# A change to a kernel

A Trainium2 kernel in Tile for eight cores. Each change is traced through the code before it is run; then its result is given, and at the end why.

## The reference

~~~python
import numpy as np
import jax
import jax.numpy as jnp
def _softmax(x, axis=-1):
    return jax.nn.softmax(x, axis=axis)
def _gelu(x):
    return jax.nn.gelu(x, approximate=True)
def _silu(x):
    return jax.nn.silu(x)
def _sigmoid(x):
    return jax.nn.sigmoid(x)
def _layernorm(x, axis=-1, eps=1e-05):
    m = jnp.mean(x, axis=axis, keepdims=True)
    v = jnp.var(x, axis=axis, keepdims=True)
    return (x - m) / jnp.sqrt(v + eps)
def _scatter_add(tgt, idx, src, axis=0):
    return tgt.at[idx].add(src)
def _segment_sum(src, seg, n):
    return jax.ops.segment_sum(src, seg, n)
kernel_name = 'mk_adj_resnorm_d1_adj_r2_240e25'
def setup_float32(seed: int=0):
    np.random.seed(seed)
    _w = jnp.asarray
    def _rec_inputs():
        import jax
        import jax.numpy as jnp
        _gk = jax.random.key(0)
        x = -0.0002928 + 1 * jax.random.normal(jax.random.fold_in(_gk, 1), (3327, 512), jnp.float32)
        _w = (1.0 + jnp.arange(3327, dtype=jnp.float32)) ** (-0.5)
        _w = _w / _w.mean()
        _pij = jnp.clip(0.00120228 * _w[:, None] * _w[None, :], 0.0, 1.0)
        _a = jax.random.uniform(jax.random.fold_in(_gk, 2), (3327, 3327)) < _pij
        _af = _a.astype(jnp.float32)
        adj = _af
        return (x, adj)
    x, adj = _rec_inputs()
    def _L0_gnn_setup():
        import jax, jax.numpy as jnp
        import numpy as np
        import math
        SENT_DIM = 512
        N_SENT = 2048
        key = jax.random.key(0)
        ks = jax.random.split(key, 8)
        D = SENT_DIM
        s = 1.0 / math.sqrt(D)
        return {'sent_embed': jax.random.normal(ks[0], (N_SENT, D), dtype=jnp.float32), 'adj_tensor': jax.random.randint(ks[1], (N_SENT, N_SENT), 0, 2).astype(jnp.float32), 'W_q': jax.random.uniform(ks[2], (D, D), jnp.float32, -s, s), 'b_q': jax.random.uniform(ks[3], (D,), jnp.float32, -s, s), 'W_k': jax.random.uniform(ks[4], (D, D), jnp.float32, -s, s), 'b_k': jax.random.uniform(ks[5], (D,), jnp.float32, -s, s), 'W_v': jax.random.uniform(ks[6], (D, D), jnp.float32, -s, s), 'b_v': jax.random.uniform(ks[7], (D,), jnp.float32, -s, s)}
    _L0_gnn_all = _L0_gnn_setup()
    _L0_gnn_in = {k: v for k, v in _L0_gnn_all.items() if k in ('W_q', 'b_q', 'W_k', 'b_k', 'W_v', 'b_v')}
    del _L0_gnn_all
    return {'x': x, 'adj': adj, 'L0_gnn_W_q': _L0_gnn_in['W_q'], 'L0_gnn_b_q': _L0_gnn_in['b_q'], 'L0_gnn_W_k': _L0_gnn_in['W_k'], 'L0_gnn_b_k': _L0_gnn_in['b_k'], 'L0_gnn_W_v': _L0_gnn_in['W_v'], 'L0_gnn_b_v': _L0_gnn_in['b_v']}
def reference_float32(x, adj, L0_gnn_W_q, L0_gnn_b_q, L0_gnn_W_k, L0_gnn_b_k, L0_gnn_W_v, L0_gnn_b_v):
    import jax
    import jax.numpy as jnp
    def _L0_gnn_ref(sent_embed, adj_tensor, W_q, b_q, W_k, b_k, W_v, b_v):
        import jax, jax.numpy as jnp
        import numpy as np
        import math
        SENT_DIM = 512
        N_SENT = 2048
        q = sent_embed @ W_q.T + b_q
        k = sent_embed @ W_k.T + b_k
        v = sent_embed @ W_v.T + b_v
        scale = 1.0 / math.sqrt(sent_embed.shape[-1])
        z = scale * (q @ k.T)
        spare_z = z * adj_tensor
        spare_z = jnp.where(spare_z == 0.0, jnp.asarray(-10000.0, spare_z.dtype), spare_z)
        attn = jax.nn.softmax(spare_z, axis=1)
        out = attn @ v
        return jax.nn.relu(out)
    x = _layernorm(x + _L0_gnn_ref(x, adj, L0_gnn_W_q, L0_gnn_b_q, L0_gnn_W_k, L0_gnn_b_k, L0_gnn_W_v, L0_gnn_b_v), axis=-1)
    return x
_drawn_inputs = setup_float32
def setup_float32(seed=0):
    import zlib
    import numpy as np
    out = dict(_drawn_inputs(seed))
    spreads = {}
    factors = {'L0_gnn_b_q': 28.826, 'L0_gnn_b_k': 64.0, 'L0_gnn_b_v': 3.276}
    for name, (base, spread) in spreads.items():
        noise = np.random.default_rng([zlib.crc32(name.encode()), seed]).standard_normal(out[name].shape)
        drawn = base * np.exp(spread * noise) if base else spread * noise
        out[name] = jnp.asarray(drawn.astype(out[name].dtype))
    for name, factor in factors.items():
        out[name] = (out[name] * factor).astype(out[name].dtype)
    return out
def setup_inputs():
    return {k: jnp.asarray(v).astype(jnp.bfloat16) for k, v in setup_float32(0).items()}
def reference(**inputs):
    out = reference_float32(**{k: v.astype(jnp.float32) for k, v in inputs.items()})
    return jax.tree.map(lambda v: v.astype(jnp.bfloat16), out)
~~~

## The kernel

This version passes the check below.

~~~python
import math
from concourse import mybir
import concourse.bass as bass
from concourse.libnrt import PhysicalAddress, get_dma_mask_from_physical, logical_to_physical_core_id
from concourse.masks import make_identity
F = mybir.dt.float32
B = mybir.dt.bfloat16
A = mybir.AluOpType
AF = mybir.ActivationFunctionType
AX = mybir.AxisListType
N = 3327
D = 512
R = 416
NT = 26
SCALE = 1.0 / math.sqrt(D)
NEG = -10000.0
DEP = mybir.DependencyInfo(mybir.DependencyClass.Sync, mybir.DependencyReason.DATA)
LOW = -3.0e38
def input_shard_spec():
    return {}
def kernel(tc, ins, outs):
    nc = tc.nc
    x, adj, out = ins["x"], ins["adj"], outs[0]
    wq, bq = ins["L0_gnn_W_q"], ins["L0_gnn_b_q"]
    wk, bk = ins["L0_gnn_W_k"], ins["L0_gnn_b_k"]
    wv, bv = ins["L0_gnn_W_v"], ins["L0_gnn_b_v"]
    groups = [list(range(8))]
    PS = bass.MemoryType.PSUM
    with (
        tc.tile_pool(name="const", bufs=1) as cp,
        tc.tile_pool(name="work", bufs=2) as wp,
        tc.tile_pool(name="ps_s", bufs=2, space=PS) as ps_s,
        tc.tile_pool(name="ps_t", bufs=2, space=PS) as ps_t,
        tc.tile_pool(name="ps_a", bufs=1, space=PS) as ps_a,
        tc.tile_pool(name="ps_m", bufs=1, space=PS) as ps_m,
        tc.manual_schedule(engines={
            mybir.EngineType.PE, mybir.EngineType.Pool, mybir.EngineType.DVE, mybir.EngineType.Activation,
        }),
    ):
        ident = cp.tile([128, 128], B, name="ident")
        make_identity(nc, ident[:])
        warm = cp.tile([128, 512], B, name="warm")
        nc.vector.memset(warm[:], 0.0)
        identf = cp.tile([128, 128], F, name="identf")
        ef = cp.tile([128, 32], F, name="ef")
        eb = cp.tile([128, 32], B, name="eb")
        ef4 = cp.tile([128, 4, 32], F, name="ef4")
        ones_b = cp.tile([1, 128], B, name="ones_b")
        one_f = cp.tile([1, 1], F, name="one_f")
        halfneg = cp.tile([128, 1], F, name="halfneg")
        nc.vector.tensor_copy(out=identf[:], in_=ident[:])
        nc.vector.tensor_reduce(
            out=ef[:], in_=identf[:].rearrange("p (g i) -> p i g", g=4), axis=AX.X, op=A.add
        )
        nc.vector.tensor_copy(out=eb[:], in_=ef[:])
        nc.gpsimd.tensor_copy(out=ef4[:], in_=ef[:, None, :].to_broadcast([128, 4, 32]))
        nc.vector.memset(ones_b[:], 1.0)
        nc.vector.memset(one_f[:], 1.0)
        nc.vector.memset(halfneg[:], -0.5)
        wqk = cp.tile([128, 8, D], B, name="wqk")
        wq_sb, wk_sb = wqk[:, 0:4, :], wqk[:, 4:8, :]
        wv_sb = cp.tile([128, 4, D], B, name="wv_sb")
        bq_sb = cp.tile([128, 4], B, name="bq_sb")
        bk_sb = cp.tile([128, 4], B, name="bk_sb")
        bv_sb = cp.tile([1, D], B, name="bv_sb")
        wqv = wq.rearrange("(p c) d -> p c d", c=4)
        nc.scalar.dma_start(out=wq_sb[:, 0:2], in_=wqv[:, 0:2])
        nc.scalar.dma_start(out=bq_sb[:], in_=bq.rearrange("(p c) -> p c", c=4))
        nc.scalar.dma_start(out=bk_sb[:], in_=bk.rearrange("(p c) -> p c", c=4))
        pid = nc.sync.partition_id()
        r0 = nc.sync.snap(pid * R)
        r3 = nc.s_assert_within(
            nc.sync.snap(r0 + 384 - pid // 7), 383, N - 32,
            skip_runtime_bounds_check_because="the core index is at most 7, and at 7 the row is 3295",
        )
        x_own = cp.tile([128, 3, D], B, name="x_own")
        x_own3 = cp.tile([32, D], B, name="x_own3")
        nc.sync.dma_start(
            out=x_own[:], in_=x[bass.ds(r0, 384), :].rearrange("(t p) d -> p t d", p=128)
        )
        nc.sync.dma_start(out=x_own3[:], in_=x[bass.ds(r3, 32), :])
        nc.sync.dma_start(out=wq_sb[:, 2:4], in_=wqv[:, 2:4])
        nc.sync.dma_start(out=wk_sb, in_=wk.rearrange("(p c) d -> p c d", c=4))
        nc.sync.dma_start(out=bv_sb[:], in_=bv.rearrange("(o d) -> o d", o=1))
        adj_t = [cp.tile([128, 8 * R], B, name=f"adj{t}") for t in range(3)]
        adj3 = cp.tile([128, 2 * R], B, name="adj3")
        x_sb = cp.tile([128, NT, D], B, name="x_sb")
        x_rem = cp.tile([64, 4, D], B, name="x_rem")
        pw = ps_m.tile([128, 512], F, name="misc")
        for k in range(7):
            nc.tensor.matmul(pw[:], lhsT=warm[:, 0:128], rhs=warm[:], start=True, stop=True)
        xA = cp.tile([128, 4, 8, 256], B, name="xA")
        xB = cp.tile([128, 4, 8, 160], B, name="xB")
        with tc.collective(replica_groups=groups, shared_outs=[xA[:], xB[:]], sems=2) as cc:
            bqf = cp.tile([128, 4], F, name="bqf")
            nc.vector.tensor_copy(out=bqf[:], in_=bq_sb[:])
            def bank(i):
                if i < 2:
                    return ps_t.tile([128, 8, 128], B, name="pt")
                if i < 4:
                    return ps_s.tile([128, 8, 256], B, name="s")
                return ps_m.tile([128, 8, 128], B, name="misc") if i == 4 else ps_a.tile([128, 8, 128], B, name="ax")
            wqT = cp.tile([128, 4, 4, 128], B, name="wqT")
            xoT = cp.tile([128, 4, R], B, name="xoT")
            def wq_T(c, i, eng):
                pt = bank(i)
                for d in range(4):
                    nc.tensor.transpose(pt[:, d, :], wq_sb[:, c, d * 128 : (d + 1) * 128], ident[:])
                eng(out=wqT[:, :, c, :], in_=pt[:, 0:4, :])
            def xo_T(t, i, eng):
                w = 128 if t < 3 else 32
                src = x_own[:, t, :] if t < 3 else x_own3[:]
                pt = bank(i)
                for c in range(4):
                    nc.tensor.transpose(
                        pt[:, c, 0:w], src[:, c * 128 : (c + 1) * 128], ident[0:w, 0:w]
                    )
                return eng(out=xoT[:, :, t * 128 : t * 128 + w], in_=pt[:, 0:4, 0:w])
            act, dve = nc.scalar.copy, nc.vector.tensor_copy
            wq_T(0, 0, dve)
            wq_T(1, 1, act)
            xo_T(0, 2, dve)
            xo_T(1, 3, act)
            xo_T(2, 4, dve)
            own = xo_T(3, 5, dve)
            wq_T(2, 0, act)
            wq_T(3, 1, dve)
            adj0 = nc.sync.dma_start(out=adj_t[0][:, 0:N], in_=adj[bass.ds(r0, 128), :])
            tc.add_manual_dep(adj0.ins, own.ins.name, DEP, reason="the all-gather goes first")
            q_sb = cp.tile([128, 4, R], B, name="q_sb")
            for e in range(4):
                if e == 0:
                    pq = ps_m.tile([128, 512], F, name="misc")
                elif e == 1:
                    pq = ps_a.tile([128, 512], F, name="ax")
                else:
                    pq = ps_t.tile([128, 512], F, name="pt")
                for d in range(4):
                    nc.tensor.matmul(
                        pq[:, 0:R], lhsT=wqT[:, d, e, :], rhs=xoT[:, d, :], start=(d == 0), stop=(d == 3)
                    )
                if e % 2 == 0:
                    gate_b = nc.scalar.activation(
                        out=q_sb[:, e, :], in_=pq[:, 0:R], func=AF.Identity, bias=bqf[:, e : e + 1], scale=1.0
                    )
                else:
                    nc.vector.tensor_scalar_add(
                        out=q_sb[:, e, :], in0=pq[:, 0:R], scalar1=bqf[:, e : e + 1]
                    )
            qo3r = cp.tile([128, 4, 128], B, name="qo3r")
            nc.vector.tensor_copy(
                out=qo3r[:].rearrange("p c (g i) -> p c g i", g=4),
                in_=q_sb[:, :, None, 384:416].to_broadcast([128, 4, 4, 32]),
            )
            i0 = cc.remote_dma_broadcast_einops(
                xA[:], xoT[:, :, 0:256], remote_sem=cc.sems[0], repeat="R p c i -> S p c R i"
            )
            i1 = cc.remote_dma_broadcast_einops(
                xB[:], xoT[:, :, 256:416], remote_sem=cc.sems[1], repeat="R p c i -> S p c R i"
            )
            tc.add_manual_dep(
                cc.last_trigger.ins, gate_b.ins.name, DEP, reason="the first adjacency tile goes first"
            )
            cc.wait_inc(cc.sems[0], i0, acquire=[xA[:]])
            cc.wait_inc(cc.sems[1], i1, acquire=[xB[:]])
        qT = cp.tile([128, 4, R], B, name="qT")
        c_sb = cp.tile([128, 4], F, name="c_sb")
        def qk_mm(pq, h):
            for c in range(4):
                for k in range(2):
                    m = 2 * h + k
                    nc.tensor.matmul(
                        pq[k][:, 0:R], lhsT=wk_sb[:, c, m * 128 : (m + 1) * 128], rhs=q_sb[:, c, :],
                        start=(c == 0), stop=(c == 3),
                    )
            nc.vector.tensor_scalar_mul(out=qT[:, 2 * h + 1, :], in0=pq[1][:, 0:R], scalar1=SCALE)
            return nc.scalar.mul(out=qT[:, 2 * h, :], in_=pq[0][:, 0:R], mul=SCALE)
        late_gate = qk_mm([ps_s.tile([128, 2, 512], F, name="s")[:, 0, :] for _ in range(2)], 0)
        pc = ps_m.tile([128, 512], F, name="misc")
        for t in range(4):
            for c in range(4):
                lhs = q_sb[:, c, t * 128 : (t + 1) * 128] if t < 3 else qo3r[:, c, :]
                nc.tensor.matmul(
                    pc[:, t : t + 1], lhsT=lhs, rhs=bk_sb[:, c : c + 1], start=(c == 0), stop=(c == 3)
                )
        nc.vector.tensor_scalar_mul(out=c_sb[:], in0=pc[:, 0:4], scalar1=SCALE)
        qk_mm([ps_t.tile([128, 512], F, name="pt") for _ in range(2)], 1)
        def late(**kw):
            d = nc.sync.dma_start(**kw)
            tc.add_manual_dep(d.ins, late_gate.ins.name, DEP, reason="the all-gather goes first")
        xr = x[0:2912, :].rearrange("(r i) d -> i r d", i=R)
        xA_sb = x_sb[:, 0:16, :].rearrange("p (r t) d -> p t r d", t=2)
        late(out=wv_sb[:], in_=wv.rearrange("(c p) d -> p c d", p=128))
        late(out=adj_t[1][:, 0:N], in_=adj[bass.ds(r0 + 128, 128), :])
        for t in range(2):
            late(out=xA_sb[:, t, 0:4, :], in_=xr[128 * t : 128 * t + 128, 0:4])
        for t in range(2):
            late(out=xA_sb[:, t, 4:7, :], in_=xr[128 * t : 128 * t + 128, 4:7])
        late(out=x_sb[:, 14:16, :], in_=x[2912:3168, :].rearrange("(t p) d -> p t d", p=128))
        late(out=x_sb[:, 16:23, :], in_=xr[256:384])
        late(out=x_sb[:, 23, :], in_=x[3168:3296, :])
        for r in range(8):
            n = 32 if r < 7 else 31
            rows = x[R * r + 384 : R * r + 384 + n, :]
            late(out=x_sb[32 * (r % 4) : 32 * (r % 4) + n, 24 + r // 4, :], in_=rows)
        late(out=adj_t[2][:, 0:N], in_=adj[bass.ds(r0 + 256, 128), :])
        for r in range(8):
            n = 32 if r < 7 else 31
            rows = x[R * r + 384 : R * r + 384 + n, :]
            late(out=x_rem[32 * (r % 2) : 32 * (r % 2) + n, r // 2, :], in_=rows)
        nc.vector.memset(adj3[96:128, 2 * R - 1 : 2 * R], 0.0)
        for g in range(4):
            n = 2 * R if g < 3 else 2 * R - 1
            late(
                out=adj3[32 * g : 32 * g + 32, 0:n],
                in_=adj[bass.ds(r3, 32), 2 * R * g : 2 * R * g + n],
            )
        xBr = cp.tile([128, 4, 8, 32], B, name="xBr")
        nc.gpsimd.tensor_copy(out=xBr[:, :, 0:7, :], in_=xB[:, :, 0:7, 128:160])
        nc.gpsimd.tensor_copy(out=xBr[:, :, 7, 0:31], in_=xB[:, :, 7, 129:160])
        nc.gpsimd.memset(xBr[:, :, 7, 31:32], 0.0)
        wvT = cp.tile([128, 4, D], B, name="wvT")
        def wvT_half(h):
            pt = ps_m.tile([128, 8, 128], B, name="misc")
            for k in range(2):
                for c in range(4):
                    nc.tensor.transpose(
                        pt[:, 4 * k + c, :], wv_sb[:, 2 * h + k, c * 128 : (c + 1) * 128], ident[:]
                    )
            return pt
        def wvT_out(h, pt):
            nc.scalar.copy(
                out=wvT[:, :, 256 * h : 256 * h + 256].rearrange("p c (k e) -> p k c e", k=2),
                in_=pt[:].rearrange("p (k c) e -> p k c e", k=2),
            )
        CH = [(0, 1024), (1024, 2048), (2048, 3072), (3072, N)]
        def columns(c, k, b):
            if k < 2:
                r = 4 * k + 2 * b
                return xA[:, c, r : r + 2, :].rearrange("p r i -> p (r i)"), 512
            if k == 2:
                return xB[:, c, 4 * b : 4 * b + 4, 0:128], 512
            return xBr[:, c, :, :].rearrange("p r i -> p (r i)")[:, 0:255], 255
        def adj_view(a, k):
            v = a[:].rearrange("p (r i) -> p r i", i=R)
            if k < 2:
                return v[:, 4 * k : 4 * k + 4, 0:256], 256
            if k == 2:
                return v[:, :, 256:384], 128
            return None, 32
        def new_m():
            return wp.tile([128, 1024], F, name="m_sb", bufs=3)
        def ts(m, n):
            e = wp.tile([128, 1024], F, name="e_sb")
            nc.vector.tensor_scalar(
                out=e[:, 0:n], in0=m[:, 0:n], scalar1=0.0, scalar2=NEG, op0=A.is_equal, op1=A.mult
            )
            return e
        def ttr(m, e, dst, n, acc):
            nc.vector.tensor_tensor_reduce(
                out=dst, in0=m[:, 0:n], in1=e[:, 0:n], scale=1.0, scalar=LOW,
                op0=A.add, op1=A.max, accum_out=acc,
            )
        class Chunk:
            def __init__(self, t, k, tt, mx):
                self.t, self.k, self.tt, self.mx = t, k, tt, mx
                self.lo, self.hi = CH[k]
                self.n = self.hi - self.lo
            def mm(self):
                t, k = self.t, self.k
                self.sp = ps_s.tile([128, 2, 512], F, name="s")
                nb = 2 if k < 3 else 1
                for c in range(4):
                    for b in range(nb):
                        rhs, w = columns(c, k, b)
                        nc.tensor.matmul(
                            self.sp[:, b, 0:w], lhsT=qT[:, c, t * 128 : (t + 1) * 128], rhs=rhs,
                            start=(c == 0), stop=(c == 3),
                        )
                return self
            def _adj(self):
                return adj_view(adj_t[self.t], self.k)
            def p1(self):
                t, k, n = self.t, self.k, self.n
                self.m = m = new_m()
                spf = self.sp[:].rearrange("p a b -> p (a b)")
                def go(lo, hi, w, i1):
                    o, i0 = m[:, lo:hi], spf[:, lo:hi]
                    if w:
                        o = o.rearrange("p (r i) -> p r i", i=w)
                        i0 = i0.rearrange("p (r i) -> p r i", i=w)
                    nc.vector.scalar_tensor_tensor(
                        out=o, in0=i0, scalar=c_sb[:, t : t + 1], in1=i1, op0=A.add, op1=A.mult
                    )
                if k < 3:
                    i1, w = self._adj()
                    go(0, n, w, i1)
                else:
                    a = adj_t[t][:].rearrange("p (r i) -> p r i", i=R)
                    go(0, 224, 32, a[:, 0:7, 384:416])
                    go(224, 255, 0, a[:, 7, 384:415])
                return self
            def p1_act(self):
                t, n = self.t, self.n
                self.m = new_m()
                nc.scalar.activation(
                    out=self.m[:, 0:n], in_=self.sp[:].rearrange("p a b -> p (a b)")[:, 0:n],
                    func=AF.Identity, bias=c_sb[:, t : t + 1], scale=1.0,
                )
                return self
            def p1_pool(self):
                i1, w = self._adj()
                mv = self.m[:, 0 : self.n].rearrange("p (r i) -> p r i", i=w)
                nc.gpsimd.tensor_tensor(out=mv, in0=mv, in1=i1, op=A.mult)
                return self
            def ts(self):
                self.e = ts(self.m, self.n)
                return self
            def ttr(self):
                ttr(self.m, self.e, self.tt[:, self.lo : self.hi], self.n, self.mx[:, self.k : self.k + 1])
                return self
        class Rows:
            def __init__(self, t):
                self.tt = wp.tile([128, N], F, name="tt")
                self.mx = wp.tile([128, 4], F, name="mx")
                self.ch = [Chunk(t, k, self.tt, self.mx) for k in range(4)]
            def negmax(self, n=4):
                self.nm = wp.tile([128, 1], F, name="nm")
                nc.vector.tensor_reduce(out=self.nm[:], in_=self.mx[:, 0:n], axis=AX.X, op=A.max, negate=True)
                return self.nm
            def exp_begin(self):
                self.P = wp.tile([128, N], B, name="P")
                self.ls = wp.tile([128, 4], F, name="ls")
            def exp(self, k, nm=None):
                lo, hi = CH[k]
                nm = self.nm if nm is None else nm
                nc.scalar.activation(
                    out=self.P[:, lo:hi], in_=self.tt[:, lo:hi], func=AF.Exp, bias=nm[:], scale=1.0,
                    accum_out=self.ls[:, k : k + 1],
                )
            def sums(self):
                l = wp.tile([128, 1], F, name="l")
                nc.vector.tensor_reduce(out=l[:], in_=self.ls[:], axis=AX.X, op=A.add)
                self.rl = wp.tile([128, 1], F, name="rl")
                nc.vector.reciprocal(out=self.rl[:], in_=l[:])
            def pt_begin(self):
                self.pT = wp.tile([128, NT, 128], B, name="pT")
                self.pts = {}
            def T(self, g):
                b = 8 * g
                pt = self.pts[g] = ps_t.tile([128, 8, 128], B, name="pt")
                for k in range(min(8, NT - b)):
                    lo = (b + k) * 128
                    hi = min(lo + 128, N)
                    nc.tensor.transpose(pt[0 : hi - lo, k, :], self.P[:, lo:hi], ident[:])
            def evac(self, g, eng):
                b, pt, pT = 8 * g, self.pts[g], self.pT
                if g < 3:
                    eng(out=pT[:, b : b + 8, :], in_=pt[:])
                else:
                    eng(out=pT[:, b, :], in_=pt[:, 0, :])
                    eng(out=pT[0:127, b + 1, :], in_=pt[0:127, 1, :])
            def AX(self, ax, g, first=0, last=NT - 1):
                for j in range(8 * g, min(8 * g + 8, NT)):
                    k = 128 if j < NT - 1 else 127
                    nc.tensor.matmul(
                        ax, lhsT=self.pT[0:k, j, :], rhs=x_sb[0:k, j, :], start=(j == first),
                        stop=(j == last),
                    )
        def y_mm(t, aT):
            w = 128 if t < 3 else 32
            if t < 2:
                halves = [(ps_m.tile([128, 512], F, name="misc"), 0, D)]
            else:
                first = ps_m.tile([128, 512], F, name="misc") if t == 2 else new_ax()
                halves = [(first, 0, 256), (ps_t.tile([128, 512], F, name="pt"), 256, D)]
            for y, lo, hi in halves:
                o = y[0:w, 0 : hi - lo]
                nc.tensor.matmul(o, lhsT=ones_b[:, 0:w], rhs=bv_sb[:, lo:hi], start=True, stop=False)
                for c in range(4):
                    nc.tensor.matmul(
                        o, lhsT=aT[:, c, 0:w], rhs=wvT[:, c, lo:hi], start=False, stop=(c == 3)
                    )
            return halves
        class Out:
            def __init__(self, t, halves):
                self.t, self.halves = t, halves
                self.w = w = 128 if t < 3 else 32
                self.x_res = x_own[:, t, :] if t < 3 else x_own3[:]
                self.h = wp.tile([128, D], F, name="h", bufs=2)
                self.st = wp.tile([128, 2, 6], F, name="st")
                self.mv = wp.tile([128, 2], F, name="mv")
                self.rs = wp.tile([128, 1], F, name="rs")
                self.o = wp.tile([w, D], B, name=f"o{w}", bufs=2 if w == 128 else 1)
            def relu_res(self, k):
                w, (y, lo, hi) = self.w, self.halves[k]
                nc.vector.scalar_tensor_tensor(
                    out=self.h[0:w, lo:hi], in0=y[0:w, 0 : hi - lo], scalar=0.0, in1=self.x_res[:, lo:hi],
                    op0=A.max, op1=A.add,
                )
                nc.vector.bn_stats(out=self.st[0:w, k, :], in_=self.h[0:w, lo:hi])
            def stats(self):
                w, n = self.w, len(self.halves)
                nc.vector.bn_aggr(out=self.mv[0:w], in_=self.st[0:w, 0:n, :].rearrange("p a b -> p (a b)"))
                rs = self.rs[0:w]
                nc.vector.tensor_scalar_add(out=rs, in0=self.mv[0:w, 1:2], scalar1=1e-5)
                nc.gpsimd.tensor_tensor(out=rs, in0=rs, in1=halfneg[0:w], op=A.pow)
            def norm(self):
                w = self.w
                nc.vector.tensor_scalar(
                    out=self.o[:], in0=self.h[0:w], scalar1=self.mv[0:w, 0:1], scalar2=self.rs[0:w],
                    op0=A.subtract, op1=A.mult,
                )
            def send(self, cc):
                t = self.t
                rc, sems = rcs[t], cc.sems[2 * t : 2 * t + 2]
                for arm in tc.SwitchCoreId([mybir.EngineType.Pool], n=128):
                    rank = arm.logical % 8
                    chip = [logical_to_physical_core_id(arm.logical - rank + r) for r in range(8)]
                    masks = [get_dma_mask_from_physical(c, chip[0]) for c in chip]
                    root = PhysicalAddress.from_phys(chip[0])
                    if rank:
                        cc.remote_dma(
                            rc[:, rank, :], self.o[:], remote_sem=sems[rank // 4], pid=root.pnc,
                            routing_id=root.rid, dma_engine_mask=masks[rank],
                        )
                    else:
                        if t == 0:
                            cc.wait_entry_barrier(synchronizes=[])
                        for k, ranks in enumerate(((1, 2, 3), (4, 5, 6, 7))):
                            n = sum(masks[r].bit_count() for r in ranks)
                            cc.wait_inc(sems[k], n, acquire=[rc[:, ranks[0] : ranks[-1] + 1, :]])
            def store(self):
                t, w, rc = self.t, self.w, rcs[self.t]
                lo = 128 * t
                rows = out[0:2912, :].rearrange("(r i) d -> i r d", i=R)[lo : lo + w]
                nc.sync.dma_start(out=rows[:, 0], in_=self.o[:])
                nc.sync.dma_start(out=rows[:, 1:4], in_=rc[:, 1:4, :])
                nc.sync.dma_start(out=rows[:, 4:7], in_=rc[:, 4:7, :])
                if t < 3:
                    nc.sync.dma_start(out=out[2912 + lo : 2912 + lo + w, :], in_=rc[:, 7, :])
                else:
                    nc.sync.dma_start(out=out[N - 31 : N, :], in_=rc[1:32, 7, :])
        def finish(cc, t, y):
            f = Out(t, y)
            f.relu_res(0)
            f.stats()
            f.norm()
            f.send(cc)
            with tc.If(pid == 0):
                f.store()
        def a_T(axn, w):
            aT = wp.tile([128, 4, 128], B, name="aT")
            if w == 128:
                pab = ps_t.tile([128, 8, 128], B, name="pt")
                for c in range(4):
                    nc.tensor.transpose(pab[:, c, :], axn[:, c * 128 : (c + 1) * 128], ident[:])
                nc.scalar.copy(out=aT[:], in_=pab[:, 0:4, :])
            else:
                pa = ps_t.tile([128, 512], F, name="pt")
                for c in range(4):
                    nc.tensor.matmul(
                        pa[:, c * 32 : (c + 1) * 32], lhsT=axn[:, c * 128 : (c + 1) * 128], rhs=eb[:],
                        start=True, stop=True,
                    )
                nc.scalar.copy(
                    out=aT[:, :, 0:w], in_=pa[:, 0:128].rearrange("p (c i) -> p c i", c=4)
                )
            return aT
        def AX_end(ax, rl):
            axn = wp.tile([128, D], B, name="axn")
            nc.scalar.activation(out=axn[:], in_=ax, func=AF.Copy, scale=rl[:])
            return axn
        def S_small_mm():
            sp = ps_s.tile([128, 2, 512], F, name="s")
            for c in range(4):
                for b in range(3):
                    for g in range(4):
                        if b == 0:
                            rhs = xA[:, c, 2 * g : 2 * g + 2, :].rearrange("p r i -> p (r i)")
                            dst = sp[32 * g : 32 * g + 32, 0, :]
                        elif b == 1:
                            rhs = xB[:, c, 2 * g : 2 * g + 2, 0:128]
                            dst = sp[32 * g : 32 * g + 32, 1, 0:256]
                        else:
                            rhs = xBr[:, c, 2 * g : 2 * g + 2, :].rearrange("p r i -> p (r i)")
                            dst = sp[32 * g : 32 * g + 32, 1, 256:320]
                        nc.tensor.matmul(
                            dst, lhsT=qT[:, c, 384:416], rhs=rhs, start=(c == 0 and b < 2),
                            stop=(c == 3), tile_position=(0, 32 * g), skip_group_check=(b > 0),
                        )
            return sp
        def S_small_max(sp):
            spf = sp[:].rearrange("p a b -> p (a b)")
            tt = wp.tile([128, N], F, name="tt")
            mx = wp.tile([128, 4], F, name="mx")
            m_sb = new_m()
            a3 = adj3[:].rearrange("p (r i) -> p r i", i=R)
            n = 2 * R
            for lo, w, i0 in ((0, 256, 0), (512, 128, 256), (768, 32, 384)):
                nc.vector.scalar_tensor_tensor(
                    out=m_sb[:, lo : lo + 2 * w].rearrange("p (r i) -> p r i", i=w),
                    in0=spf[:, lo : lo + 2 * w].rearrange("p (r i) -> p r i", i=w),
                    scalar=c_sb[:, 3:4], in1=a3[:, :, i0 : i0 + w], op0=A.add, op1=A.mult,
                )
            nc.vector.memset(m_sb[96:128, n - 1 : n], LOW)
            ttr(m_sb, ts(m_sb, n), tt[:, 0:n], n, mx[:, 0:1])
            return tt, mx
        def small_max(mx):
            pmx = new_ax()
            nc.tensor.transpose(pmx[0:1, 0:128], mx[:, 0:1], identf[:])
            m32 = wp.tile([1, 32], F, name="m32")
            nc.vector.tensor_reduce(
                out=m32[:], in_=pmx[0:1, 0:128].rearrange("p (g i) -> p i g", g=4), axis=AX.X, op=A.max,
                negate=True,
            )
            m128 = wp.tile([1, 4, 32], F, name="m128")
            nc.vector.tensor_copy(out=m128[:], in_=m32[:, None, :].to_broadcast([1, 4, 32]))
            return m128
        def small_exp(tt, m128):
            n = 2 * R
            pm2 = new_ax()
            nc.tensor.matmul(
                pm2[:, 0:1], lhsT=m128[:].rearrange("p a b -> p (a b)"), rhs=one_f[:], start=True, stop=True
            )
            nm = wp.tile([128, 1], F, name="nm")
            nc.vector.tensor_copy(out=nm[:], in_=pm2[:, 0:1])
            P = wp.tile([128, N], B, name="P")
            ls = wp.tile([128, 4], F, name="ls")
            nc.scalar.activation(
                out=P[:, 0:n], in_=tt[:, 0:n], func=AF.Exp, bias=nm[:], scale=1.0, accum_out=ls[:, 0:1]
            )
            return P, ls
        def small_sum(ls):
            pl = new_ax()
            nc.tensor.matmul(
                pl[:, 0:1], lhsT=ef4[:].rearrange("p a b -> p (a b)"), rhs=ls[:, 0:1], start=True, stop=True
            )
            rl = wp.tile([128, 1], F, name="rl")
            nc.vector.reciprocal(out=rl[:], in_=pl[:, 0:1])
            return rl
        def T_small(P):
            pt = ps_t.tile([128, 8, 128], B, name="pt")
            for k in range(6):
                nc.tensor.transpose(pt[:, k, :], P[:, k * 128 : (k + 1) * 128], ident[:])
            nc.tensor.transpose(pt[0:64, 6, :], P[:, 768:832], ident[:])
            pT = wp.tile([128, NT, 128], B, name="pT")
            nc.vector.tensor_copy(out=pT[:, 0:6, :], in_=pt[:, 0:6, :])
            nc.vector.tensor_copy(out=pT[0:64, 6, :], in_=pt[0:64, 6, :])
            return pT
        def AX_small(ax, pT, ks):
            for k in ks:
                for g in range(4):
                    if k < 4:
                        kk, rhs = 128, x_sb[:, 2 * (2 * g + k // 2) + k % 2, :]
                    elif k < 6:
                        kk, rhs = 128, x_sb[:, 16 + 2 * g + k - 4, :]
                    else:
                        kk = 64 if g < 3 else 63
                        rhs = x_rem[0:kk, g, :]
                    nc.tensor.matmul(
                        ax[32 * g : 32 * g + 32, :], lhsT=pT[0:kk, k, 32 * g : 32 * g + 32], rhs=rhs,
                        start=(k == 0), stop=(k == 6), tile_position=(0, 32 * g),
                    )
        def new_ax():
            return ps_a.tile([128, 512], F, name="ax")
        rcs = [wqk[:]]
        for ap in (xA[:, 0:2], xA[:, 2:4], xB[0:32].rearrange("p c r i -> p (c r i)")[:, 0 : 8 * D]):
            flat = ap if len(ap.shape) == 2 else ap.rearrange("p c r i -> p (c r i)")
            rcs.append(flat.rearrange("p (r f) -> p r f", f=D))
        r0_, r1_ = Rows(0), Rows(1)
        a, b = r0_.ch, r1_.ch
        a[0].mm()
        a[0].p1().ts()
        a[1].mm()
        a[1].p1()
        a[0].ttr()
        a[1].ts().ttr()
        nm0 = r0_.negmax(2)
        b[0].mm()
        b[0].p1_act()
        a[2].mm()
        a[2].p1_act()
        r0_.exp_begin()
        r0_.exp(0)
        r0_.exp(1)
        a[2].p1_pool()
        b[0].p1_pool()
        a[3].mm()
        a[3].p1().ts().ttr()
        a[2].ts().ttr()
        nm = r0_.negmax()
        pw0 = wvT_half(0)
        b[1].mm()
        b[1].p1()
        r0_.pt_begin()
        r0_.T(0)
        r0_.evac(0, act)
        r0_.T(1)
        r0_.evac(1, act)
        r0_.exp(2)
        r0_.exp(3)
        corr = wp.tile([128, 1], F, name="corr")
        nc.scalar.activation(out=corr[:], in_=nm0[:], func=AF.Exp, bias=nm[:], scale=-1.0)
        wvT_out(0, pw0)
        b[0].ts().ttr()
        b[1].ts()
        ax = new_ax()
        r0_.AX(ax[:], 0, 0, 15)
        b[2].mm()
        b[2].p1()
        b[1].ttr()
        b[2].ts()
        r0_.AX(ax[:], 1, 0, 15)
        ax_a = wp.tile([128, D], F, name="h", bufs=2)
        act(out=ax_a[:], in_=ax[:])
        b[3].mm()
        b[3].p1()
        b[2].ttr()
        b[3].ts().ttr()
        r1_.negmax()
        r0_.T(2)
        r0_.evac(2, act)
        r0_.T(3)
        r0_.evac(3, act)
        wvT_out(1, wvT_half(1))
        r2_ = Rows(2)
        c = r2_.ch
        c[0].mm()
        r1_.exp_begin()
        for k in range(4):
            r1_.exp(k)
        c[0].p1().ts()
        ax = new_ax()
        r0_.AX(ax[:], 2, 16)
        r0_.AX(ax[:], 3, 16)
        l = wp.tile([128, 1], F, name="l")
        l2 = wp.tile([128, 2], F, name="l2")
        nc.vector.tensor_reduce(
            out=l2[:], in_=r0_.ls[:].rearrange("p (a b) -> p a b", b=2), axis=AX.X, op=A.add
        )
        nc.vector.scalar_tensor_tensor(
            out=l[:], in0=l2[:, 0:1], scalar=corr[:], in1=l2[:, 1:2], op0=A.mult, op1=A.add
        )
        rl = wp.tile([128, 1], F, name="rl")
        nc.vector.reciprocal(out=rl[:], in_=l[:])
        c[0].ttr()
        nc.vector.scalar_tensor_tensor(
            out=ax_a[:], in0=ax_a[:], scalar=corr[:], in1=ax[:], op0=A.mult, op1=A.add
        )
        axn = wp.tile([128, D], B, name="axn")
        nc.scalar.activation(out=axn[:], in_=ax_a[:], func=AF.Copy, scale=rl[:])
        c[1].mm()
        c[1].p1().ts().ttr()
        r1_.sums()
        r1_.pt_begin()
        ax = new_ax()
        r1_.T(0)
        r1_.evac(0, act)
        r1_.T(1)
        r1_.evac(1, act)
        c[2].mm()
        c[2].p1().ts()
        c[3].mm()
        c[3].p1()
        c[2].ttr()
        c[3].ts().ttr()
        r2_.negmax()
        r1_.AX(ax[:], 0)
        aT = a_T(axn, 128)
        r1_.T(2)
        r1_.evac(2, act)
        r2_.exp_begin()
        r2_.exp(0)
        r2_.exp(1)
        r1_.AX(ax[:], 1)
        sp3 = S_small_mm()
        tt3, mx3 = S_small_max(sp3)
        with tc.collective(replica_groups=groups, shared_outs=rcs, sems=8) as cc:
            y = y_mm(0, aT)
            r1_.T(3)
            r1_.evac(3, act)
            r2_.exp(2)
            r2_.exp(3)
            r2_.pt_begin()
            r2_.T(0)
            r2_.evac(0, act)
            finish(cc, 0, y)
            r1_.AX(ax[:], 2)
            r2_.T(1)
            r1_.AX(ax[:], 3)
            axn = AX_end(ax[:], r1_.rl)
            r2_.evac(1, act)
            r2_.sums()
            ax = ps_s.tile([128, 2, 512], F, name="s")[:, 0, :]
            r2_.AX(ax, 0)
            aT = a_T(axn, 128)
            m128 = small_max(mx3)
            r2_.T(2)
            r2_.evac(2, act)
            r2_.AX(ax, 1)
            P3, ls3 = small_exp(tt3, m128)
            y = y_mm(1, aT)
            r2_.T(3)
            r2_.evac(3, act)
            finish(cc, 1, y)
            pT3 = T_small(P3)
            r2_.AX(ax, 2)
            rl3 = small_sum(ls3)
            r2_.AX(ax, 3)
            axn = AX_end(ax, r2_.rl)
            ax3 = ps_s.tile([128, 2, 512], F, name="s")[:, 0, :]
            AX_small(ax3, pT3, range(0, 3))
            aT = a_T(axn, 128)
            AX_small(ax3, pT3, range(3, 7))
            axn = AX_end(ax3, rl3)
            y2 = y_mm(2, aT)
            aT = a_T(axn, 32)
            y3 = y_mm(3, aT)
            f2, f3 = Out(2, y2), Out(3, y3)
            f2.relu_res(0)
            f2.relu_res(1)
            f2.stats()
            f3.relu_res(0)
            f2.norm()
            f2.send(cc)
            f3.relu_res(1)
            f3.stats()
            f3.norm()
            f3.send(cc)
            with tc.If(pid == 0):
                f2.store()
                f3.store()
~~~

## The check

Each version is built for the chip and then run in the instruction-level simulator with its race detector on. The run must end, and the outputs must be finite and agree with the reference within bounds. A version can fail by a data race, a semaphore race, a deadlock, NaN or inf, wrong values, a read of memory that it has not written, or a refusal by the build. The simulator fills memory that was never written with NaN and refuses most reads of bytes that still belong to an earlier tile. Tile gives a tile its slot at its first write; tiles of one tag take their slots in the order in which the code first writes them, while other ready work may be reordered; a deadlock over slots is found when the kernel is built. The race detector takes semaphore waits and drains, with what follows from them, as order. Queue order serves between TensorE's matmuls and transposes, except in the row-tile case below; on another engine it does not order a compute instruction's write after an earlier compute instruction's read, whatever the distance. It also counts as data races, when nothing orders them, two engines on one PSUM bank and 32-partition quadrant, reads included; two matmuls from different row tiles of one tiling mode into one bank and quadrant; and two Pool instructions in which different Q7 cores both read or both write the same 16 partitions, the cores being counted from each operand's start partition. A wait on an engine's compute instruction covers its earlier compute instructions. Most reads of SBUF or PSUM bytes last written under another tensor's name are refused, padding included.

## Change 1, to the kernel above

~~~diff
--- before.py
+++ after.py
@@ -261,6 +261,9 @@
                 out=dst, in0=m[:, 0:n], in1=e[:, 0:n], scale=1.0, scalar=LOW,
                 op0=A.add, op1=A.max, accum_out=acc,
             )
+        def order(g):
+            js = range(8 * g, min(8 * g + 8, NT))
+            return js if g else (0, 2, 4, 6, 1, 3, 5, 7)
         class Chunk:
             def __init__(self, t, k, tt, mx):
                 self.t, self.k, self.tt, self.mx = t, k, tt, mx
@@ -361,13 +364,13 @@
                     eng(out=pT[:, b, :], in_=pt[:, 0, :])
                     eng(out=pT[0:127, b + 1, :], in_=pt[0:127, 1, :])
             def AX(self, ax, g, first=0, last=NT - 1):
-                for j in range(8 * g, min(8 * g + 8, NT)):
+                for j in order(g):
                     k = 128 if j < NT - 1 else 127
                     nc.tensor.matmul(
                         ax, lhsT=self.pT[0:k, j, :], rhs=x_sb[0:k, j, :], start=(j == first),
                         stop=(j == last),
                     )
-        def y_mm(t, aT):
+        def y_begin(t):
             w = 128 if t < 3 else 32
             if t < 2:
                 halves = [(ps_m.tile([128, 512], F, name="misc"), 0, D)]
@@ -375,11 +378,15 @@
                 first = ps_m.tile([128, 512], F, name="misc") if t == 2 else new_ax()
                 halves = [(first, 0, 256), (ps_t.tile([128, 512], F, name="pt"), 256, D)]
             for y, lo, hi in halves:
-                o = y[0:w, 0 : hi - lo]
-                nc.tensor.matmul(o, lhsT=ones_b[:, 0:w], rhs=bv_sb[:, lo:hi], start=True, stop=False)
+                nc.scalar.copy(out=y[0:w, 0 : hi - lo], in_=bvb[0:w, lo:hi])
+            return halves
+        def y_mm(t, aT, halves):
+            w = 128 if t < 3 else 32
+            for y, lo, hi in halves:
                 for c in range(4):
                     nc.tensor.matmul(
-                        o, lhsT=aT[:, c, 0:w], rhs=wvT[:, c, lo:hi], start=False, stop=(c == 3)
+                        y[0:w, 0 : hi - lo], lhsT=aT[:, c, 0:w], rhs=wvT[:, c, lo:hi], start=False,
+                        stop=(c == 3), skip_group_check=True,
                     )
             return halves
         class Out:
@@ -398,6 +405,8 @@
                     out=self.h[0:w, lo:hi], in0=y[0:w, 0 : hi - lo], scalar=0.0, in1=self.x_res[:, lo:hi],
                     op0=A.max, op1=A.add,
                 )
+            def bn(self, k):
+                w, (y, lo, hi) = self.w, self.halves[k]
                 nc.vector.bn_stats(out=self.st[0:w, k, :], in_=self.h[0:w, lo:hi])
             def stats(self):
                 w, n = self.w, len(self.halves)
@@ -444,6 +453,7 @@
         def finish(cc, t, y):
             f = Out(t, y)
             f.relu_res(0)
+            f.bn(0)
             f.stats()
             f.norm()
             f.send(cc)
@@ -590,6 +600,8 @@
         a[3].p1().ts().ttr()
         a[2].ts().ttr()
         nm = r0_.negmax()
+        pb = new_ax()
+        nc.tensor.matmul(pb[:], lhsT=ones_b[:], rhs=bv_sb[:], start=True, stop=True)
         pw0 = wvT_half(0)
         b[1].mm()
         b[1].p1()
@@ -603,6 +615,8 @@
         corr = wp.tile([128, 1], F, name="corr")
         nc.scalar.activation(out=corr[:], in_=nm0[:], func=AF.Exp, bias=nm[:], scale=-1.0)
         wvT_out(0, pw0)
+        bvb = cp.tile([128, D], F, name="bvb")
+        nc.vector.tensor_copy(out=bvb[:], in_=pb[:])
         b[0].ts().ttr()
         b[1].ts()
         ax = new_ax()
@@ -677,7 +691,8 @@
         sp3 = S_small_mm()
         tt3, mx3 = S_small_max(sp3)
         with tc.collective(replica_groups=groups, shared_outs=rcs, sems=8) as cc:
-            y = y_mm(0, aT)
+            y = y_begin(0)
+            y_mm(0, aT, y)
             r1_.T(3)
             r1_.evac(3, act)
             r2_.exp(2)
@@ -700,7 +715,8 @@
             r2_.evac(2, act)
             r2_.AX(ax, 1)
             P3, ls3 = small_exp(tt3, m128)
-            y = y_mm(1, aT)
+            y = y_begin(1)
+            y_mm(1, aT, y)
             r2_.T(3)
             r2_.evac(3, act)
             finish(cc, 1, y)
@@ -712,19 +728,25 @@
             ax3 = ps_s.tile([128, 2, 512], F, name="s")[:, 0, :]
             AX_small(ax3, pT3, range(0, 3))
             aT = a_T(axn, 128)
+            y2 = y_begin(2)
             AX_small(ax3, pT3, range(3, 7))
             axn = AX_end(ax3, rl3)
-            y2 = y_mm(2, aT)
+            y_mm(2, aT, y2)
             aT = a_T(axn, 32)
-            y3 = y_mm(3, aT)
+            y3 = y_begin(3)
+            y_mm(3, aT, y3)
             f2, f3 = Out(2, y2), Out(3, y3)
             f2.relu_res(0)
             f2.relu_res(1)
+            f2.bn(0)
+            f2.bn(1)
             f2.stats()
             f3.relu_res(0)
             f2.norm()
             f2.send(cc)
             f3.relu_res(1)
+            f3.bn(0)
+            f3.bn(1)
             f3.stats()
             f3.norm()
             f3.send(cc)
~~~

### Trace

1. The hunks, in order.
- `order(g)`: group 0 of the AX matmuls runs j as 0,2,4,6,1,3,5,7; other groups are unchanged.
- `y_mm` is split. `y_begin` allocates the halves (tag `misc`, or `misc`/`ax` plus `pt`) and ScalarE copies `bvb` into PSUM. `y_mm` keeps only the four matmuls per half, all `start=False`, with `skip_group_check=True`.
- `relu_res` loses `bn_stats`, which moves to `bn(k)`; `finish` calls it.
- `pb = new_ax()` receives a ones-by-`bv_sb` matmul; `bvb` (const, 128 x 512 fp32) is copied from it by VectorE.
- The calls become `y_begin` then `y_mm`; `y_begin(2)` moves between the two `AX_small` calls.

2. AX order. For `r0_.AX(ax[:], 0, 0, 15)`, j=0 is still first (`start=(j == first)`), then 2, 4, 6, 1, 3, 5, 7; group 1 runs 8 to 15 and stops at 15. The second run, `first=16`, uses groups 2 and 3 in range order, ending at 25 with k=127. Each j appears once, so the sum is unchanged.

3. `pb` and `bvb`. Is `bvb` written before use? `nc.vector.tensor_copy(out=bvb[:], in_=pb[:])` covers 128 x 512, and `pb` is fully written by one matmul with M=128, N=512 from `ones_b` and the loaded `bv_sb`. The first reader is `y_begin(0)`, much later. `ps_a` has one slot; the next first write under `ax` is AX group 0, which needs that VectorE copy. VectorE instructions before the copy depend on PE work issued earlier (`b[1].mm()`, `a[3].mm()`), so no cycle forms.

4. Space. Const tiles come to about 120,440 bytes per partition: `x_sb` 26,624, three `adj_t` 19,968, `xA` 16,384, `xB` 10,240, `wqk` 8,192, `wv_sb`, `x_rem`, `wqT` and `wvT` 4,096 each, and the rest 22,648. `bvb` makes that 122,488. Work tiles: `m_sb` 12,288, `e_sb` 8,192, `tt` 26,616, `P` 13,308, `pT` 13,312, `h` 4,096, `o128` and `o32` 3,072, `axn` and `aT` 4,096, `m32` and `m128` 1,280, small ones some 700 when padded. That is about 87,000, for a total near 209,500 against about 208 KiB. It fits by a few KiB.

5. `bn` split. `f2.relu_res(0)`, `f2.relu_res(1)`, `f2.bn(0)`, `f2.bn(1)`, then `stats`: both slots of `st` are written before `bn_aggr`. `finish` calls `bn(0)` for the single half. For t=3, `f3.bn(0)` and `f3.bn(1)` precede `f3.stats()`. Nothing is read early.

6. The ScalarE write into PSUM: fp32, a 4-byte dtype, from SBUF; legal. Each half's columns and its `w` partitions are all written under the new tile's name, and matmul and copy share the tile, so Tile orders them across engines. The slots also free normally: the `misc` tenant before `y_begin(2)` is y(1), released by `finish(cc, 1, y)`'s `relu_res`, coded earlier. `ax` before `y_begin(3)` is `pl`, released by `reciprocal`.

7. Does a matmul without `start` add to a ScalarE seed? The Trainium skill's PSUM page states that VectorE and ScalarE writes neither set nor clear the written bits; a matmul without the first flag adds where the bit is set and overwrites where it is clear. So the bits left by the earlier tenant of each bank decide. The tenants are followed below.

8. y(0), tag `misc`, one bank. The previous tenant is `wvT_half(1)`: eight bf16 transposes into `pt[:, 4 * k + c, :]`. By the skill, such a transpose clears the bank's bits as a first-flag matmul does, and does not set its own. So at c=0 of `y_mm(0, ...)` all 512 columns overwrite the seed; c=1..3 then add. The bias vanishes for tile 0. Should the simulator set bits for a transpose, this site would depend on that; the next one does not.

9. y(1), `misc` again. The y(0) matmuls wrote all 512 columns over 128 partitions with no clear, so the bits are set. y(1) adds onto its seed correctly. The first half of y2, columns 0..255 of the same bank, is right for the same reason.

10. y3, first half, `new_ax()`. The last tenant of `ax` is `pl` from `small_sum`: `nc.tensor.matmul(pl[:, 0:1], ..., start=True, stop=True)`. That clears the whole 2 KiB bank on all four quadrants (M=128) and sets only column 0. No later `new_ax()` comes before y3, because `ax3` lives in `ps_s`. Then `y_begin(3)` seeds `y[0:32, 0:256]` by ScalarE, and the c=0 matmul with `start=False` adds at column 0 and overwrites columns 1..255. The bias is lost there on every schedule, and this uses ordinary matmuls only.

11. y3, second half, tag `pt`, two slots. Order of tenants: `T_small`, `pab` of tile 2, y2's half, `pa` of `a_T(axn, 32)`, then y3's half. y2's half is live until `f2.relu_res(1)`; if VectorE has not finished that when y3's half is first written, y3 takes the slot of `pa`. `pa` had four `start=True` matmuls of 32 columns; each clears the bank, so only columns 96..127 keep bits. In that case the bias is lost in columns 0..95 and 128..255. y2's half follows `T_small` transposes, and so loses its seed too by step 8's rule.

12. Size of the error. `b_v` is uniform within 1/sqrt(512) = 0.0442, times 3.276: up to about 0.145 per column. It is added before the ReLU, then to `x` of unit scale, then normalised. Where the ReLU passes, the output shifts by up to about 0.1, well beyond bf16 rounding. The rows hit are at least 384..415 of each core, and also tile 0 and half of tile 2 if transposes clear. Everything stays finite, since overwritten data are valid products.

13. Forecast. Order, slots, space and the moved statistics all close. The failing point is the seed: `start=False` onto ScalarE-written PSUM in banks whose bits were cleared by `pl[:, 0:1]`, by `pa` if y3 takes its slot, and by transposes. With `pl[:, 0:1]` this happens on every schedule and raises no error, so the outputs should be finite and wrong. The remaining doubt is the check's tolerance, which is not printed.

Verdict before the run: it gives wrong values (chance of passing: 5 in 100).

### Result

The version gave wrong values.

~~~text
AssertionError: relative error 4.054927e-02 > 2e-2
assert 0.040549265590450106 < 0.02
~~~

## Trying a fix

Steps 7 to 11 found this fault. The relative error of 4.054927e-02 against the bound 2e-2 is the bias from `bvb` being overwritten where `start=False` meets clear bits. Adding `bvb` while evacuating, after a group with a first flag, removes that dependence and keeps bias off TensorE.

~~~diff
--- before.py
+++ after.py
@@ -379,5 +379,5 @@
                 halves = [(first, 0, 256), (ps_t.tile([128, 512], F, name="pt"), 256, D)]
             for y, lo, hi in halves:
-                nc.scalar.copy(out=y[0:w, 0 : hi - lo], in_=bvb[0:w, lo:hi])
+                assert hi - lo <= 512
             return halves
         def y_mm(t, aT, halves):
@@ -386,6 +386,6 @@
                 for c in range(4):
                     nc.tensor.matmul(
-                        y[0:w, 0 : hi - lo], lhsT=aT[:, c, 0:w], rhs=wvT[:, c, lo:hi], start=False,
-                        stop=(c == 3), skip_group_check=True,
+                        y[0:w, 0 : hi - lo], lhsT=aT[:, c, 0:w], rhs=wvT[:, c, lo:hi],
+                        start=(c == 0), stop=(c == 3),
                     )
             return halves
@@ -402,6 +402,8 @@
             def relu_res(self, k):
                 w, (y, lo, hi) = self.w, self.halves[k]
+                h = self.h[0:w, lo:hi]
+                nc.vector.tensor_tensor(out=h, in0=y[0:w, 0 : hi - lo], in1=bvb[0:w, lo:hi], op=A.add)
                 nc.vector.scalar_tensor_tensor(
-                    out=self.h[0:w, lo:hi], in0=y[0:w, 0 : hi - lo], scalar=0.0, in1=self.x_res[:, lo:hi],
+                    out=h, in0=h, scalar=0.0, in1=self.x_res[:, lo:hi],
                     op0=A.max, op1=A.add,
                 )
~~~

Each half's first matmul now overwrites, the other three add, and VectorE adds the bias before the ReLU, so no earlier tenant matters. No tile is added; first writes under `misc`, `ax` and `pt` keep their order. The in-place use of `h` reads and writes the same elements, and every operand starts at partition 0. A second fault could be hidden behind the wrong values, but the trace closes the AX order and the statistics. Chance of passing: 93 in 100.

The patched version passed the check.

The run confirms that the bias no longer depends on older bits; the patched version was not run on a chip. The patch cures the fault and gives up the ScalarE seed: `y_begin` now only allocates, beside an idle `assert`, and VectorE gains six additions. "keeps bias off TensorE" is too broad, since `nc.tensor.matmul(pb[:], lhsT=ones_b[:], rhs=bv_sb[:], start=True, stop=True)` still builds `bvb` there.

## Why change 1 failed

The deciding rule is on the Trainium skill's PSUM page: ScalarE leaves the written bits alone, and a matmul without the first flag adds only where its bit is set. Before the change, each half's bias matmul with `start=True` wrote the bias and set the bits itself. A chip would be harmed as well: the page describes these bits as measured on trn2, with no error raised.

The trace in hindsight. The forecast was right. Step 7 decided it, and step 10 made the loss of the bias in tile 3 certain with ordinary matmuls.

Step 12 is false in "rows 384..415 of each core". Core 7 holds 3327 - 2912 = 415 rows and starts its last tile at row 3295, so that tile is local rows 383 to 414, of which 384 to 414 are stored.

The result settles the tolerance doubt of step 13. It does not settle step 8's doubt about how the simulator treats transposes: the failing run names no rows, and in the patched version no half depends on the bits that a transpose left.

To carry over. When a bias matmul with the first flag is replaced by a nonzero ScalarE or VectorE seed in PSUM, follow the earlier matmuls and transposes in each bank and quadrant that the group writes, and check which columns they left with the written bit set: the group adds to the seed only there.
